# A change to a kernel

A Trainium2 kernel in raw Bass. Each change is traced through the code before it is run; then its result is given, and at the end why.

## The inputs

From the reference program:

~~~python
kernel_name = 'mk_vit_tower_d1_tok_img1024_r4_604493'
~~~

The reference program's inputs, by name, type and shape:

~~~text
x: float32 [8, 3, 256, 256]
L0_tok_scharr: float32 [2, 1, 3, 3]
L0_attn_Wq: float32 [256, 256]
L0_attn_bq: float32 [256]
L0_attn_Wk: float32 [256, 256]
L0_attn_bk: float32 [256]
L0_attn_Wv: float32 [256, 256]
L0_attn_bv: float32 [256]
L0_ffn_Wg: float32 [8, 256]
L0_ffn_W1: float32 [8, 1024, 256]
L0_ffn_b1: float32 [8, 1024]
L0_ffn_Wo: float32 [256, 512]
L0_ffn_bo: float32 [256]
~~~

## The kernel

This version passes the check below. Parts that the changes do not touch are left out, as marked.

~~~python
from contextlib import ExitStack
import concourse.bass as bass
from concourse import mybir
F32 = mybir.dt.float32
F32R = mybir.dt.float32r
BF16 = mybir.dt.bfloat16
I32 = mybir.dt.int32
U32 = mybir.dt.uint32
ALU = mybir.AluOpType
ACT = mybir.ActivationFunctionType
AX = mybir.AxisListType
# ... lines 12 to 17 stand in the diff
HEAD = SIZE // 16
EXPERTS, TOP = 8, 2
H = 512
KH = H // P
REGION = IMAGES * SIZE + P
MAX_TILES = (IMAGES * SIZE * TOP + EXPERTS * (P - 1)) // P
LEAST_TILES = IMAGES * SIZE * TOP // P
ROWS = (EXPERTS + 1) * REGION
# ... lines 26 to 32 stand in the diff
def shape_constants():
    import numpy as np
    c = np.zeros((P, C_ALL), np.float32)
    r = np.arange(P)
    c[:, C_ID:C_ID + P] = np.eye(P)
    c[:, C_UP:C_UP + P] = r[:, None] == r[None, :] - 1
    c[:, C_DOWN:C_DOWN + P] = r[:, None] == r[None, :] + 1
    c[:, C_MASK:C_MASK + P] = np.where(r[:, None] // HEAD == r[None, :] // HEAD, 0.0, NEVER)
    c[:, C_BEFORE:C_BEFORE + P] = r[:, None] < r[None, :]
    c[:, C_IOTA:C_IOTA + EXPERTS] = np.arange(EXPERTS)
# ... lines 43 to 55 stand in the diff
    def overlaid(whole, *parts):
        with nc.sbuf_tensor(whole[0], [P, whole[1]], whole[2]) as tensor:
            pass
        tensors = [sb(name, [P, words], dt) for name, words, dt in parts]
        rest = whole[1] - sum(words for _, words, _ in parts)
        sb(f"{whole[0]}_rest", [P, rest])
# ... lines 62 to 76 stand in the diff
    GW = SIZE + 2
    gray_hi = w1_lo[:, LAST:LAST + 2 * GW].rearrange("p (t c) -> p t c", t=2)
    gray_lo = w1_lo[:, LAST + 2 * GW:LAST + 4 * GW].rearrange("p (t c) -> p t c", t=2)
    halo_in = w1_lo[0:9, LAST + 4 * GW:LAST + 4 * GW + 2 * SIZE].rearrange("p (t c) -> p t c", t=2)
    halo_w = w1_hi[0:9, LAST:LAST + 4 * P].rearrange("p (t k o) -> p t k o", t=2, k=2)
    front_w, _, late_1 = overlaid(("front_w", 6 * 2 * P + 2 * 2 * KD * D, F32R), ("below", 2 * KH * D, F32R), ("late_1", 2 * H, F32))
# ... lines 83 to 88 left out
    shared = sb("shared", [P, EXPERTS * 2 * H])
    xs_img = shared[:, 0:3072].rearrange("p (b c t w) -> p b c t w", b=2, c=3, t=2)
    gray = shared[:, 3072:3584].rearrange("p (t w) -> p t w", t=2)
    xn1 = shared[:, 3584:4096].rearrange("p (t w) -> p t w", t=2)
    stage = shared[:, 4096:7168].rearrange("p (b w) -> p b w", b=NS)
# ... lines 94 to 118 stand in the diff
    sumT = [a.rearrange("p (g k t) -> p g k t", g=2, k=KH) for a in (front_w[:, 2 * KH * D:2 * KH * D + 2 * H], xT[:, :])]
    cst = sb("cst", [P, C_UP])
    ident = cst[:, C_ID:C_ID + P]
    before = sb("before", [P, P], BF16)
    ones = sb("ones", [P, P], BF16)
    bv_all = sb("bv_all", [P, D])
    bo_all = sb("bo_all", [P, D])
# ... lines 126 to 131 left out
    mv = sb("mv", [P, 2, 2, 2])
    vare = sb("vare", [P, 2, 2])
    rstd = sb("rstd", [P, 2, 2])
    neg_half = sb("neg_half", [P, 2])
# ... lines 136 to 147 left out
    best_f = sb("best_f", [P, 2, TOP])
    chosen_all = sb("chosen_all", [P, TILES, TOP, EXPERTS], BF16)
# ... lines 150 to 152 left out
    weight = sb("weight", [P, TILES * TOP])
    wsum = sb("wsum", [P, 2])
    place = sb("place", [P, 2, EXPERTS])
# ... lines 156 to 177 stand in the diff
    ps_conv = bank[0:2]
    ps_xT, ps_q, ps_k, ps_v, ps_s, ps_pv = bank[2:8]
    ps_rank, ps_xn2T, ps_gate, ps_pT = ps_q, ps_k, ps_s, ps_pv
# ... lines 181 to 184 left out
    ps_y = bank[0:2]
    S = {n: sem(n) for n in (
        "consts_in taps_in halo_taps_in qkv_in small_in regions_zeroed pads_set bf_set "
        "before_made bands_made bands_split halo_made qkv_hi qkv_split band_hi "
        "gray_first gray_made gray_hi_made gray_split conv_done edge_made h_made "
# ... lines 190 to 198 stand in the diff
    stage_in = [sem(f"stage_in{i}") for i in range(NS)]
    scattered = [sem(f"scattered{i}") for i in range(2)]
# ... lines 201 to 207 stand in the diff
    CHUNKS = EXPERTS * KD
    EARLY = IMAGES
    def live(u):
        return 0 <= u < IMAGES
    def three(k_range):
# ... lines 213 to 221 stand in the diff
    def _(sp):
        def load_image(u):
            if u >= 2:
                sp.wait_ge(S["gray_made"], u - 1)
            sp.dma_start(xs_img[:, u % 2], x[u].rearrange("c (t p) w -> p c t w", p=P)).then_inc(x_in[u % 2], 16)
        sp.dma_start(cst[:, :], consts[:, 0:C_UP]).then_inc(S["consts_in"], 16)
        sp.dma_start(early, consts[:, C_UP:C_ALL]).then_inc(S["consts_in"], 16)
        load_image(0)
        sp.dma_start(stage_qkv[:, 0], wqT.rearrange("(k p) e -> p k e", p=P)).then_inc(S["qkv_in"], 16)
        sp.dma_start(stage_qkv[:, 1], wkT.rearrange("(k p) e -> p k e", p=P)).then_inc(S["qkv_in"], 16)
        sp.dma_start(stage_qkv[:, 2], wvT.rearrange("(k p) e -> p k e", p=P)).then_inc(S["qkv_in"], 16)
# ... lines 233 to 241 stand in the diff
        def load_chunk(c):
            if c == 2:
                sp.wait_ge(S["qkv_split"], 3)
            if c >= NS:
                sp.wait_ge(S["w1_lo_made"], c - NS + 1)
# ... lines 247 to 260 left out
        for s in range(STEPS):
            if live(s - 4):
                u = s - 4
                sp.wait_ge(S["res_made"], 2 * (u + 1))
# ... lines 265 to 274 left out
            if s == IMAGES:
                sp.wait_ge(S["xT_done"], IMAGES)
                sp.wait_ge(S["h_made"], 2 * IMAGES)
                sp.wait_ge(S["w1_lo_made"], EARLY)
# ... lines 279 to 284 left out
        u = IMAGES - 1
        sp.wait_ge(S["res_made"], 2 * (u + 1))
        sp.dma_start(resid[u * SIZE:(u + 1) * SIZE, :].rearrange("(t p) w -> p t w", p=P),
                             h_all[:, u % 4]).then_inc(res_stored[u % 4], 16)
# ... lines 289 to 328 stand in the diff
    def _(act):
        act.dma_start(taps[:, :], scharr.rearrange("k o a b -> (k o a b)").partition_broadcast(P)).then_inc(S["taps_in"], 16)
        for c in range(3):
            with nc.allow_non_contiguous_dma(reason="18 values"):
                act.dma_start(htap[3 * c:3 * c + 3, 0, :], scharr.rearrange("k o a b -> b (k o a)")).then_inc(S["halo_taps_in"], 16)
        def gray_first(u):
# ... lines 335 to 337 left out
            act.activation(gray, xs_img[:, u % 2, 0], ACT.Copy, scale=GRAY[0]).then_inc(S["gray_first"], 1)
        def gray_high(u):
# ... lines 340 to 342 left out
            act.activation(gray_hi[:, :, 1:1 + SIZE], gray, ACT.Copy).then_inc(S["gray_hi_made"], 1)
# ... lines 344 to 350 left out
        def split_high(c, staged, ready, loads):
            act.wait_ge(ready, loads)
            act.activation(w1_hi[:, c * 2 * H:(c + 1) * 2 * H], staged, ACT.Copy).then_inc(S["w1_hi_made"], 1)
        def split_late(c):
            split_high(c, late[(c - EARLY) % 2], late_in[(c - EARLY) % 2], 16 * ((c - EARLY) // 2 + 1))
        gray_first(0)
        act.wait_ge(S["bands_made"], 6)
        act.activation(band[:, 0], band_raw, ACT.Copy).then_inc(S["band_hi"], 1)
        gray_high(0)
        act.dma_start(bv_all[:, :], bv.partition_broadcast(P)).then_inc(S["small_in"], 16)
        act.dma_start(bo_all[:, :], bo.partition_broadcast(P)).then_inc(S["small_in"], 16)
# ... lines 362 to 430 left out
        def e_high(j, p, first=False):
            act.wait_ge(S["e_T"], j + 1)
# ... lines 433 to 436 left out
        def e_sigmoid(j, p, first=False):
            act.wait_ge(S["e_b_made"], j + 1)
            if not first:
                act.wait_ge(S["e_out_made"], j - 1)
            act.activation(e_sig[:, p], e_b[:, p], ACT.Sigmoid).then_inc(S["e_sig_made"], 1)
        e_high(0, 0, True)
        e_high(1, 1, True)
        act.wait_ge(res_stored[3], 16 * IMAGES // 4)
# ... lines 445 to 447 left out
        def two_tiles(i):
            e_high(2 * i + 1, 1)
            e_sigmoid(2 * i, 0)
            e_high(2 * i + 2, 0)
            e_sigmoid(2 * i + 1, 1)
# ... lines 453 to 463 stand in the diff
            if not first:
# ... lines 465 to 485 stand in the diff
        def split_low(c, staged):
            pool.wait_ge(S["w1_hi_made"], c + 1)
            cols = slice(c * 2 * H, (c + 1) * 2 * H)
            pool.tensor_tensor(w1_lo[:, cols], staged, w1_hi[:, cols].bitcast(F32), ALU.subtract)\
                .then_inc(S["w1_lo_made"], 1)
        steps = 0
        def inverse_deviation(norm, u, moments, made):
            nonlocal steps
            pool.wait_ge(S[moments], u + 1)
            pool.tensor_scalar(vare[:, norm], mv[:, norm, :, 1], EPS_LN, None, ALU.add).then_inc(S["pool_step"], 1)
            steps += 1
            pool.wait_ge(S["pool_step"], steps)
            pool.tensor_tensor(rstd[:, norm], vare[:, norm], neg_half[:, :], ALU.pow).then_inc(S[made], 1)
        pool.memset(neg_half[:, :], -0.5).then_inc(S["pool_step"], 1)
        steps += 1
        pool.wait_ge(S["pool_step"], steps)
        def scatter(u):
            pool.wait_ge(S["places_made"], u + 1)
            for t in range(2):
                for k in range(TOP):
                    pool.indirect_dma_start(
                        rows_in, bass.IndirectOffsetOnAxis(ap=place_i[:, 2 * u + t, k:k + 1], axis=0),
                        xn2[:, u % 2, t, :], None).then_inc(scattered[u % 2], 16)
        def load_late(c):
            pool.dma_start(late[(c - EARLY) % 2], w1_chunk(c)).then_inc(late_in[(c - EARLY) % 2], 16)
        for s in range(STEPS):
# ... lines 512 to 515 left out
            if s == IMAGES + 1:
                pool.wait_ge(S["pv_done"], IMAGES)
                pool.wait_ge(S["v_done"], IMAGES)
                load_late(EARLY)
                load_late(EARLY + 1)
            if live(s - 3) and not live(s):
                scatter(s - 3)
            if live(s):
# ... lines 524 to 555 stand in the diff
        def mark(ins):
            nonlocal steps
            steps += 1
            ins.then_inc(S["dve_step"], 1)
        def settle():
            dve.wait_ge(S["dve_step"], steps)
        def step(ins):
            mark(ins)
            settle()
# ... lines 565 to 574 left out
        for dy, diagonal in ((0, early[:, 0:P]), (1, ident), (2, early[:, P:2 * P])):
            for k in range(2):
                for dx in range(3):
                    w = taps[:, 9 * k + 3 * dy + dx:9 * k + 3 * dy + dx + 1]
                    b = band_raw[:, 3 * k + dx, :]
                    if dy == 0:
                        last = dve.tensor_scalar(b, diagonal, w, None, ALU.mult)
                    else:
                        last = dve.scalar_tensor_tensor(b, diagonal, w, b, ALU.mult, ALU.add)
                    if dy == 2:
                        last.then_inc(S["bands_made"], 1)
# ... lines 586 to 599 left out
        dve.tensor_tensor(band[:, 1], band_raw, band[:, 0].bitcast(F32), ALU.subtract).then_inc(S["bands_split"], 1)
# ... lines 601 to 617 left out
        def moments(norm, made):
            settle()
            for t in range(2):
                last = dve.bn_aggr(mv[:, norm, t, :], stats[:, norm, t, :])
            last.then_inc(S[made], 1)
# ... lines 623 to 629 stand in the diff
            dve.wait_ge(S["edge_made"], 2 * u + t + 1)
            if u >= 4:
                dve.wait_ge(res_stored[u % 4], 16 * (u // 4))
            dve.tensor_tensor(h_all[:, u % 4, t], edge[:, t, 0], edge[:, t, 1], ALU.add).then_inc(S["h_made"], 1)
# ... lines 634 to 650 left out
        def top_best():
            settle()
            for t in range(2):
                last = dve.max(best[:, t, :], gprob[:, t, :])
            mark(last)
        def top_which():
            settle()
            for t in range(2):
                last = dve.max_index(best_at[:, t, :], best[:, t, :], gprob[:, t, :])
            mark(last)
            mark(dve.tensor_tensor(den[:, :], best[:, :, 0], best[:, :, 1], ALU.add))
        def top_which_f():
            settle()
            mark(dve.tensor_copy(best_f[:, :, :], best_at[:, :, 0:TOP]))
            mark(dve.tensor_scalar(den[:, :], den[:, :], EPS_TOP, None, ALU.add))
        def top_chosen(u):
            settle()
            iota = cst[:, C_IOTA:C_IOTA + EXPERTS].unsqueeze(1).unsqueeze(1).broadcast_to([P, 2, TOP, EXPERTS])
# ... lines 669 to 674 stand in the diff
                mark(dve.tensor_copy(earlier[:, 0, :], earlier[:, 2, :]))
            settle()
            mark(dve.tensor_tensor(hit[:, :, :], chosen_all[:, 2 * u:2 * u + 2, 0, :], chosen_all[:, 2 * u:2 * u + 2, 1, :], ALU.add))
            mark(dve.tensor_tensor(weights_at(u), best[:, :, 0:TOP], pairs(den, TOP), ALU.mult))
# ... lines 679 to 681 left out
        def top_all(u):
            settle()
            dve.tensor_tensor(earlier[:, 2, :], earlier[:, 1, :], hit[:, 1, :], ALU.add).then_inc(S["hits_made"], 1)
# ... lines 685 to 688 left out
        def add_bias(u):
            settle()
            h = h_all[:, u % 4]
            for t in range(2):
                dve.scalar_tensor_tensor(h[:, t], bo_all[:, :], wsum[:, t:t + 1], h[:, t],
                                         ALU.mult, ALU.add).then_inc(S["res_made"], 1)
# ... lines 695 to 705 left out
        for s in range(STEPS):
# ... lines 707 to 775 left out
            if live(s - 1):
# ... lines 777 to 780 left out
                for t in range(2):
                    last = dve.tensor_tensor_reduce(masked[:, t], ps_s[:, t * P:(t + 1) * P], cst[:, C_MASK:C_MASK + P],
                                                    1.0, NEVER, ALU.add, ALU.max, smax[:, t:t + 1])
                step(last)
                dve.tensor_scalar(nsmax[:, :], smax[:, :], -1.0, None, ALU.mult).then_inc(S["masked_made"], 1)
# ... lines 786 to 791 left out
            if live(s - 1):
# ... lines 793 to 797 left out
                dve.tensor_tensor(v_sb, ps_v[:, :].rearrange("p (t e) -> p t e", t=2),
                                  bv_all[:, :].unsqueeze(1).broadcast_to([P, 2, D]), ALU.add).then_inc(S["v_made"], 1)
            if gated and new:
                topk_places(s - 3)
        dve.wait_ge(S["count_done"], 1)
        rows_of_expert = ps_count
        dve.tensor_tensor(pad_f[:, :], rows_of_expert[0:1], cst[0:1, C_BASE:C_BASE + EXPERTS], ALU.add)
        step(dve.tensor_scalar(tiles_i[:, 0], rows_of_expert, float(P - 1), None, ALU.add))
        dve.tensor_copy(pad_i[:, :], pad_f[:, :]).then_inc(S["pads_set"], 1)
        add_bias(IMAGES - 1)
# ... lines 808 to 821 stand in the diff
        dve.tensor_scalar(tab_w[:, :], need, float(KD), None, ALU.add)
# ... lines 823 to 845 stand in the diff
            off = dve.value_load(tab_b[0:1, ds(j, 1)], min_val=0, max_val=(EXPERTS - 1) * 2 * H)
            dve.wait_ge(S["e_b_done"], j + 1)
            if not first:
                dve.wait_ge(S["e_sig_made"], j - 1)
            dve.tensor_tensor(e_b[:, p], ps_b[p][:, :], b1_all[:, ds(off + H, H)], ALU.add).then_inc(S["e_b_made"], 1)
            dve.wait_ge(S["e_a_done"], j + 1)
            dve.tensor_tensor(e_a[:, p], ps_a[p][:, :], b1_all[:, ds(off, H)], ALU.add).then_inc(S["e_a_read"], 1)
            dve.wait_ge(S["e_a_read"], j + 1)
# ... lines 854 to 862 stand in the diff
        def two_tiles(i):
            e_low(2 * i + 1, 1)
# ... lines 865 to 910 stand in the diff
            pe.wait_ge(S["gray_split"], u + 1)
            if u >= 1:
                pe.wait_ge(S["edge_made"], 2 * u + t - 1)
            for k in range(2):
                dst = ps_conv[t][:, k * SIZE:(k + 1) * SIZE]
# ... lines 916 to 921 left out
                last = pe.matmul(dst, halo_w[:, t, k, :], halo_in[:, t, :], start=False, stop=True)
            last.then_inc(S["conv_done"], 1)
        def project(u, w, ps, done):
            for m in range(KD):
                for n, (g, f, k) in enumerate(three(range(KD))):
                    last = pe.matmul(ps[:, m * SIZE:(m + 1) * SIZE], wqkv[w][:, g, k, m * P:(m + 1) * P],
                                     xT_f[:, f, k, :], start=(n == 0), stop=(n == 3 * KD - 1))
            last.then_inc(S[done], 1)
        def gate(u):
            pe.wait_ge(S["xn2T_made"], u + 1)
            pe.wait_ge(S["masked_made"], min(u + 2, IMAGES))
            for t in range(2):
                for k in range(KD):
                    last = pe.matmul(ps_gate[:, t * EXPERTS:(t + 1) * EXPERTS], xn2T[:, k, t * P:(t + 1) * P],
                                     wg_sb[:, k, :], start=(k == 0), stop=(k == KD - 1))
            last.then_inc(S["gate_done"], 1)
        def attend(u):
            pe.wait_ge(S["pT_made"], u + 1)
            pe.wait_ge(S["v_made"], u + 1)
            for t in range(2):
                last = pe.matmul(ps_pv[:, t * D:(t + 1) * D], probsT[:, t], v_sb[:, t], start=True, stop=True)
# ... lines 943 to 952 left out
        for s in range(STEPS):
            if live(s):
                conv(s, 0)
            if live(s - 1):
# ... lines 957 to 960 left out
                for k in range(KD):
                    for t in range(2):
                        last = pe.transpose(ps_xT[:, k * SIZE + t * P:k * SIZE + (t + 1) * P],
# ... lines 964 to 967 left out
            if live(s - 2):
# ... lines 969 to 972 left out
                for t in range(2):
                    last = pe.transpose(ps_pT[:, t * P:(t + 1) * P], probs[:, t], ident)
# ... lines 975 to 981 left out
            if live(s - 1):
# ... lines 983 to 993 left out
                for t in range(2):
                    for n, (g, f, k) in enumerate(three(range(KD))):
                        last = pe.matmul(ps_v[:, t * D:(t + 1) * D], xT_f[:, g, k, t * P:(t + 1) * P],
# ... lines 997 to 1004 left out
                for t in range(2):
                    for m in range(KD):
                        last = pe.matmul(ps_s[:, t * P:(t + 1) * P], qT[:, m, t * P:(t + 1) * P],
# ... lines 1008 to 1011 left out
            if live(s - 2):
# ... lines 1013 to 1016 left out
                for k in range(KD):
                    for t in range(2):
                        last = pe.transpose(ps_xn2T[:, k * SIZE + t * P:k * SIZE + (t + 1) * P],
# ... lines 1020 to 1022 left out
        def e_transpose(j, p, loaded, first=False):
# ... lines 1024 to 1026 left out
            for k in range(KD):
                last = pe.transpose(ps_et[p][:, k * P:(k + 1) * P], e_in[:, p, k * P:(k + 1) * P], ident)
# ... lines 1029 to 1031 left out
        def e_product(j, p, need, first=False):
# ... lines 1033 to 1035 left out
            for ps, col, done, read in ((ps_b[p], H, "e_b_done", "e_b_made"), (ps_a[p], 0, "e_a_done", "e_a_read")):
                if not first:
                    pe.wait_ge(S[read], j - 1)
                for n, (g, f, k) in enumerate(three(range(KD))):
                    last = pe.matmul(ps[:, :], xT_e[:, p, g, k, :], (w1_hi, w1_lo)[f][:, ds(off + k * 2 * H + col, H)],
# ... lines 1041 to 1048 left out
        with pe.Fori(1, MAX_TILES // 2) as i:
            need = [chunks_for(2 * i + p) for p in range(2)]
# ... lines 1051 to 1055 left out
        def c_transpose(t, b, p, first=False):
# ... lines 1057 to 1059 left out
            for k in range(KH):
                last = pe.transpose(ps_ct[p][:, k * P:(k + 1) * P], weighed[:, b, k * P:(k + 1) * P], ident)
            last.then_inc(S["c_T"], 1)
        def c_product(t, p, first=False):
            pe.wait_ge(S["c_split"], t + 1)
            if not first:
                pe.wait_ge(S["c_out"], t - 1)
            for n, (g, f, k) in enumerate(three(range(KH))):
                last = pe.matmul(ps_y[p][:, 0:D], sumT[p][:, g, k, :], wo_h[:, f, k, :],
                                 start=(n == 0), stop=(n == 3 * KH - 1))
            last.then_inc(S["c_y"], 1)
        pe.wait_ge(S["wo_split"], 1)
# ... lines 1072 to 1084 left out
def kernel(x, L0_tok_scharr, L0_attn_Wq, L0_attn_bq, L0_attn_Wk, L0_attn_bk, L0_attn_Wv, L0_attn_bv,
# ... lines 1086 to 1089 left out
    def laid(a, *axes):
        a = np.asarray(a)
        return np.ascontiguousarray(a.transpose(*axes) if axes else a)
    arrays = {
        "x": laid(x), "scharr": laid(L0_tok_scharr),
# ... lines 1095 to 1101 stand in the diff
    out = nc.dram_tensor("out", (TILES * P, D), mb.dt.float32, kind="ExternalOutput").ap()
    build(nc, out=out, **aps)
    r = run_bass_kernel_spmd(nc, [arrays], core_ids=[0])
    return r.results[0]["out"].reshape(IMAGES, SIZE, D)
~~~

## The check

Each version is built for the chip and then run in the instruction-level simulator with its race detector on. The run must end, and the outputs must be finite and agree with the reference within bounds. A version can fail by a data race, a semaphore race, a deadlock, NaN or inf, wrong values, a read of memory that it has not written, or a refusal by the build. The simulator fills memory that was never written with NaN and refuses most reads of bytes that still belong to an earlier tile.

## Change 1, to the kernel above

~~~diff
--- before.py
+++ after.py
@@ -12,6 +12,7 @@
 P = 128
 IMAGES, CHANNELS, SIZE = 8, 3, 256
 D = 256
+ROW = D + 2
 KD = D // P
 TILES_IN_IMAGE = SIZE // P
 TILES = IMAGES * TILES_IN_IMAGE
@@ -26,7 +27,7 @@
 EPS_LN, EPS_TOP = 1e-5, 1e-9
 GRAY = (0.2989, 0.587, 0.114)
 NEVER = -3.0e38
-C_ID, C_MASK, C_IOTA, C_BASE, C_SEL, C_TILE = 0, 128, 256, 264, 272, 274
+C_ID, C_MASK, C_IOTA, C_BASE, C_SEL, C_TOKEN, C_TILE = 0, 128, 256, 264, 272, 274, 276
 C_UP = C_TILE + MAX_TILES
 C_DOWN, C_BEFORE = C_UP + P, C_UP + 2 * P
 C_ALL = C_UP + 3 * P
@@ -43,13 +44,21 @@
     c[:, C_BASE:C_BASE + EXPERTS] = np.arange(EXPERTS) * REGION
     c[:9, C_SEL] = [1, 1, 1, 0, 0, 0, 1, 1, 1]
     c[:9, C_SEL + 1] = [0, 0, 0, 1, 1, 1, 0, 0, 0]
+    c[:, C_TOKEN:C_TOKEN + 2] = TOP * (r[:, None] + P * np.arange(2)[None, :])
     c[:, C_TILE:C_TILE + MAX_TILES] = np.arange(MAX_TILES)
     return c
-def build(nc, x, scharr, wqT, wkT, wvT, bq, bk, bv, wgT, w1T, b1, woT, bo, consts, zeros, out):
+def pad_rows():
+    import numpy as np
+    n = (EXPERTS + MAX_TILES - LEAST_TILES) * P
+    rows = np.zeros((n, ROW), np.float32)
+    rows[:, D] = -1
+    rows[:, D + 1] = TOP * IMAGES * SIZE - 1 + np.arange(n)
+    return rows
+def build(nc, x, scharr, wqT, wkT, wvT, bq, bk, bv, wgT, w1T, b1, woT, bo, consts, pads, out):
     ctx = ExitStack()
     with ctx:
-        _build(nc, ctx, x, scharr, wqT, wkT, wvT, bq, bk, bv, wgT, w1T, b1, woT, bo, consts, zeros, out)
-def _build(nc, ctx, x, scharr, wqT, wkT, wvT, bq, bk, bv, wgT, w1T, b1, woT, bo, consts, zeros, out):
+        _build(nc, ctx, x, scharr, wqT, wkT, wvT, bq, bk, bv, wgT, w1T, b1, woT, bo, consts, pads, out)
+def _build(nc, ctx, x, scharr, wqT, wkT, wvT, bq, bk, bv, wgT, w1T, b1, woT, bo, consts, pads, out):
     ds = bass.ds
     def sb(name, shape, dt=F32):
         return ctx.enter_context(nc.sbuf_tensor(name, shape, dt))
@@ -62,16 +71,19 @@
         return tensor, *tensors
     def sem(name):
         return ctx.enter_context(nc.semaphore(name))
-    rows_in = nc.dram_tensor("rows_in", (ROWS, D), F32, kind="Internal").ap()
-    rows_gated = nc.dram_tensor("rows_gated", (2 * MAX_TILES * P, H), F32, kind="Internal").ap()
+    rows_in = nc.dram_tensor("rows_in", (ROWS, ROW), F32, kind="Internal").ap()
+    rows_gated = nc.dram_tensor("rows_gated", (TOP * IMAGES * SIZE + (EXPERTS + MAX_TILES - LEAST_TILES) * P, H), F32,
+                               kind="Internal").ap()
     resid = nc.dram_tensor("resid", (TILES * P, D), F32, kind="Internal").ap()
     WE = KD * 2 * H
     LAST = (EXPERTS - 1) * WE
     NB = 4
-    w1_hi, top1, res_in = overlaid(("w1_hi", EXPERTS * WE, F32R), ("top1", TILES * H, F32), ("res_in", TILES * D, F32))
-    w1_lo, top2, result_all, weighed_all = overlaid(
-        ("w1_lo", EXPERTS * WE, F32R), ("top2", TILES * H, F32), ("result", NB * D, F32), ("weighed", NB * H, F32))
-    assert TILES * (H + D) <= LAST and TILES * H + NB * (H + D) <= LAST
+    w1_hi, gated_even, res_mid = overlaid(("w1_hi", EXPERTS * WE, F32R), ("gated_even", TILES * H, F32),
+                                          ("res_mid", (TILES - 2 * NB) * D, F32))
+    w1_lo, gated_odd, result_all, weighed_all = overlaid(
+        ("w1_lo", EXPERTS * WE, F32R), ("gated_odd", TILES * H, F32), ("result", NB * D, F32), ("weighed", NB * H, F32))
+    SUM_AT = TILES * H + NB * (H + D)
+    assert TILES * H + (TILES - 2 * NB) * D <= LAST and SUM_AT + 2 * H <= LAST
     result = result_all[:, :].rearrange("p (b d) -> p b d", b=NB)
     weighed = weighed_all[:, :].rearrange("p (b h) -> p b h", b=NB)
     GW = SIZE + 2
@@ -94,29 +106,33 @@
     stage_qkv = shared[:, 6656:8192].rearrange("p (w k e) -> p w k e", w=3, k=KD)
     edge = shared[:, 7168:8192].rearrange("p (t k w) -> p t k w", t=2, k=2)
     b1_all = shared[:, :]
-    work = sb("work", [P, 5888])
+    work = sb("work", [P, 5896])
     h_all = work[:, 0:2048].rearrange("p (b t w) -> p b t w", b=4, t=2)
-    xn2 = work[:, 2048:3072].rearrange("p (b t w) -> p b t w", b=2, t=2)
-    xn2T = work[:, 3072:3584].rearrange("p (k n) -> p k n", k=KD)
-    qT = work[:, 3584:4096].rearrange("p (k n) -> p k n", k=KD)
-    kT = work[:, 4096:4608].rearrange("p (k n) -> p k n", k=KD)
-    v_sb = work[:, 4608:5120].rearrange("p (t w) -> p t w", t=2)
-    masked = work[:, 5120:5376].rearrange("p (t w) -> p t w", t=2)
-    probs = work[:, 5376:5632].rearrange("p (t w) -> p t w", t=2)
-    probsT = work[:, 5632:5888].rearrange("p (t w) -> p t w", t=2)
+    xn2 = work[:, 2048:2048 + 4 * ROW].rearrange("p (b t w) -> p b t w", b=2, t=2)
+    xn2T = work[:, 3080:3592].rearrange("p (k n) -> p k n", k=KD)
+    qT = work[:, 3592:4104].rearrange("p (k n) -> p k n", k=KD)
+    kT = work[:, 4104:4616].rearrange("p (k n) -> p k n", k=KD)
+    v_sb = work[:, 4616:5128].rearrange("p (t w) -> p t w", t=2)
+    masked = work[:, 5128:5384].rearrange("p (t w) -> p t w", t=2)
+    probs = work[:, 5384:5640].rearrange("p (t w) -> p t w", t=2)
+    probsT = work[:, 5640:5896].rearrange("p (t w) -> p t w", t=2)
     band_raw = work[:, 2048:2048 + 6 * P].rearrange("p (q o) -> p q o", q=6)
-    late = (work[:, 4608:4608 + 2 * H], late_1[:, :])
+    late = (work[:, 4616:4616 + 2 * H], late_1[:, :])
     early = work[:, 2816:2816 + 3 * P]
-    wo_raw = work[:, 4608:4608 + KH * D].rearrange("p (k e) -> p k e", k=KH)
-    e_in = work[:, 0:2 * D].rearrange("p (b d) -> p b d", b=2)
-    e_b = work[:, 512:512 + 2 * H].rearrange("p (b h) -> p b h", b=2)
-    e_sig = work[:, 1536:1536 + 2 * H].rearrange("p (b h) -> p b h", b=2)
-    e_a = work[:, 2560:2560 + 2 * H].rearrange("p (b h) -> p b h", b=2)
-    e_out = work[:, 3584:3584 + 2 * H].rearrange("p (b h) -> p b h", b=2)
+    wo_raw = work[:, 4616:4616 + KH * D].rearrange("p (k e) -> p k e", k=KH)
+    e_in = work[:, 0:2 * ROW].rearrange("p (b d) -> p b d", b=2)
+    e_b = work[:, 520:520 + 2 * H].rearrange("p (b h) -> p b h", b=2)
+    e_sig = work[:, 1544:1544 + 2 * H].rearrange("p (b h) -> p b h", b=2)
+    e_a = work[:, 2568:2568 + 2 * H].rearrange("p (b h) -> p b h", b=2)
+    e_out = work[:, 3592:3592 + 2 * H].rearrange("p (b h) -> p b h", b=2)
+    tile_expert = work[:, 5640:5640 + MAX_TILES]
+    real_i, real_at = (work[0:1, 5680 + n * 2:5682 + n * 2].bitcast(I32) for n in range(2))
+    e_goal, e_to = work[:, 5684:5686], work[:, 5686:5688].bitcast(I32)
+    res_first, res_last = late_1[:, :], work[:, 4616:4616 + NB * D]
     xT = sb("xT", [P, 2 * KD * SIZE], F32R)
     xT_f = xT[:, :].rearrange("p (g k n) -> p g k n", g=2, k=KD)
     xT_e = xT[:, :].rearrange("p (b g k n) -> p b g k n", b=2, g=2, k=KD)
-    sumT = [a.rearrange("p (g k t) -> p g k t", g=2, k=KH) for a in (front_w[:, 2 * KH * D:2 * KH * D + 2 * H], xT[:, :])]
+    sumT = [a.rearrange("p (g k t) -> p g k t", g=2, k=KH) for a in (w1_lo[:, SUM_AT:SUM_AT + 2 * H], xT[:, :])]
     cst = sb("cst", [P, C_UP])
     ident = cst[:, C_ID:C_ID + P]
     before = sb("before", [P, P], BF16)
@@ -156,22 +172,16 @@
     placed = sb("placed", [P, 2, TOP, EXPERTS])
     place_f = sb("place_f", [P, 2, TOP])
     place_i = sb("place_i", [P, TILES, TOP], I32)
-    gated_i = sb("gated_i", [P, TILES, TOP], I32)
     tiles_i = sb("tiles_i", [P, 2, EXPERTS], I32)
     tiles_f = sb("tiles_f", [P, EXPERTS])
     one8 = sb("one8", [P, EXPERTS])
     ends = sb("ends", [P, EXPERTS])
-    shift = sb("shift", [P, EXPERTS])
-    shifts = work[:, 4328:4328 + TILES * TOP * EXPERTS].rearrange("p (n e) -> p n e", e=EXPERTS)
-    shift_of = work[:, 4296:4328]
-    passed, passed_n = (work[0:1, 3072 + n * 512:3072 + n * 512 + MAX_TILES * EXPERTS].rearrange("p (j e) -> p j e", e=EXPERTS)
+    passed, passed_n = (work[:, 3080 + n * 512:3080 + n * 512 + MAX_TILES * EXPERTS].rearrange("p (j e) -> p j e", e=EXPERTS)
                         for n in range(2))
-    expert_of, start_of, tiles_in, rows_before, need = (work[0:1, 4096 + n * 40:4096 + n * 40 + MAX_TILES] for n in range(5))
+    start_of, tiles_in, rows_before, need = (work[0:1, 4104 + n * 40:4104 + n * 40 + MAX_TILES] for n in range(4))
     tab_row = sb("tab_row", [1, MAX_TILES], I32)
     tab_w = sb("tab_w", [1, MAX_TILES], I32)
     tab_b = sb("tab_b", [1, MAX_TILES], I32)
-    tab_out = work[0:1, 5632:5632 + MAX_TILES].bitcast(I32)
-    real_i, real_at = (work[0:1, 5672 + n * 2:5674 + n * 2].bitcast(I32) for n in range(2))
     pad_f = sb("pad_f", [1, EXPERTS])
     pad_i = sb("pad_i", [1, EXPERTS], I32)
     bank = [ctx.enter_context(nc.psum_tensor(f"bank{i}", [P, 512], F32)) for i in range(8)]
@@ -190,9 +200,9 @@
         "mv1_made rstd1_made xn1_made xT_done xT_hi_made xT_split q_done k_done v_done q_made k_made v_made "
         "s_done masked_made probs_made pT_done pT_made pv_done srec_made h2_made mv2_made rstd2_made xn2_made "
         "xn2T_done xn2T_made gate_done logit_made gexp_made hits_made rank_done rank_read places_made "
-        "res_made gated_places_made out_rows_made count_done tables_made padded b1_in wo_in wo_hi wo_split w1_hi_made w1_lo_made "
+        "res_made count16_made count_done tables_made padded b1_in wo_in wo_hi wo_split w1_hi_made w1_lo_made "
         "e_T e_hi e_split e_b_done e_a_done e_b_made e_sig_made e_a_read e_out_made "
-        "c_res c_first c_sum c_T c_hi c_split c_y c_out dve_step pool_step").split()}
+        "res_first_in res_mid_in res_last_in c_first c_sum c_T c_hi c_split c_y c_out dve_step pool_step").split()}
     x_in = [sem(f"x_in{i}") for i in range(2)]
     late_in = [sem(f"late_in{i}") for i in range(2)]
     halo_moved = [sem(f"halo_moved{i}") for i in range(2)]
@@ -201,7 +211,7 @@
     res_stored = [sem(f"res_stored{i}") for i in range(4)]
     e_loaded = [sem(f"e_loaded{i}") for i in range(2)]
     e_stored = [sem(f"e_stored{i}") for i in range(2)]
-    c_loaded = [[sem(f"c_loaded{k}_{i}") for i in range(NB)] for k in range(TOP)]
+    c_loaded = [sem(f"c_loaded{i}") for i in range(NB)]
     c_stored = [sem(f"c_stored{i}") for i in range(NB)]
     block = ctx.enter_context(nc.Block())
     STEPS = IMAGES + 3
@@ -213,9 +223,12 @@
         return [(g, f, k) for k in k_range for g, f in ((0, 0), (0, 1), (1, 0))]
     def w1_chunk(c):
         return w1T[(c % KD) * P:(c % KD + 1) * P, c // KD, :]
+    def gated_at(i, b):
+        return (gated_even, gated_odd)[b % 2], (NB // 2 * i + b // 2) * TOP * H
+    WO_PAIR = MAX_TILES // 4
     def zero_behind(queue, e):
         r = queue.value_load(pad_i[0:1, e:e + 1], min_val=0, max_val=ROWS - P)
-        queue.dma_start(rows_in[ds(r, P), :], zeros[:, 0:D]).then_inc(S["padded"], 16)
+        queue.dma_start(rows_in[ds(r, P), :], pads[e * P:(e + 1) * P, :]).then_inc(S["padded"], 16)
     def weight_of(t, k):
         return weight[:, ds(TOP * t + k, 1)]
     @block.sync
@@ -233,9 +246,7 @@
         load_image(1)
         def zero_region(n):
             r = EXPERTS * REGION + n * P
-            sp.dma_start(rows_in[r:r + P, :], zeros[:, 0:D]).then_inc(S["regions_zeroed"], 16)
-            r = (LEAST_TILES + n) * P
-            sp.dma_start(rows_gated[r:r + P, :], zeros).then_inc(S["regions_zeroed"], 16)
+            sp.dma_start(rows_in[r:r + P, :], pads[(EXPERTS + n) * P:(EXPERTS + n + 1) * P, :]).then_inc(S["regions_zeroed"], 16)
         def load_b1(experts):
             for e in experts:
                 sp.dma_start(b1_all[:, e * 2 * H:(e + 1) * 2 * H], b1[e].partition_broadcast(P)).then_inc(S["b1_in"], 16)
@@ -289,40 +300,60 @@
         sp.wait_ge(S["tables_made"], 1)
         for n in range(2):
             sp.wait_ge(scattered[n], 16 * 4 * IMAGES // 2)
-        sp.wait_ge(S["regions_zeroed"], 16 * 2 * (MAX_TILES - LEAST_TILES))
+        sp.wait_ge(S["regions_zeroed"], 16 * (MAX_TILES - LEAST_TILES))
         sp.wait_ge(S["padded"], 16 * EXPERTS)
         for n in range(3):
             sp.wait_ge(res_stored[n], 16 * IMAGES // 4)
+        def load_residual(start, end, place, signal):
+            sp.dma_start(place.rearrange("p (t d) -> p t d", d=D),
+                         resid[start * P:end * P, :].rearrange("(t p) d -> p t d", p=P)).then_inc(S[signal], 16)
         def load_rows(j, p):
             r = sp.value_load(tab_row[0:1, ds(j, 1)], min_val=0, max_val=ROWS - P)
             sp.dma_start(e_in[:, p, :], rows_in[ds(r, P), :]).then_inc(e_loaded[p], 16)
-        def store_rows(j, p):
-            r = sp.value_load(tab_out[0:1, ds(j, 1)], min_val=0, max_val=(2 * MAX_TILES - 1) * P)
-            sp.wait_ge(S["e_out_made"], j + 1)
-            sp.dma_start(rows_gated[ds(r, P), :], e_out[:, p, :]).then_inc(e_stored[p], 16)
         load_rows(0, 0)
         load_rows(1, 1)
-        sp.wait_ge(S["e_T"], 1)
+        sp.wait_ge(S["e_split"], 1)
         load_rows(2, 0)
-        sp.wait_ge(S["out_rows_made"], 1)
-        LOOPED = (MAX_TILES - 3) // 2
-        WO_AT = 2 * LOOPED // 3
-        for start, end in ((0, WO_AT), (WO_AT, LOOPED)):
+        WO_AT, RES_AT = (MAX_TILES - 3) // 6, (MAX_TILES - 3) // 3
+        for start, end in ((0, WO_AT), (WO_AT, RES_AT), (RES_AT, (MAX_TILES - 3) // 2)):
+            if start == WO_AT:
+                sp.wait_ge(S["w1_lo_made"], CHUNKS)
+                sp.dma_start(wo_raw, woT.rearrange("(k p) e -> p k e", p=P)).then_inc(S["wo_in"], 16)
+                load_residual(0, NB, res_first, "res_first_in")
+            if start == RES_AT:
+                sp.wait_ge(S["wo_split"], 1)
+                load_residual(TILES - NB, TILES, res_last, "res_last_in")
             with sp.Fori(start, end) as i:
                 for p in range(2):
-                    sp.wait_ge(S["e_T"], 2 * i + p + 2)
+                    sp.wait_ge(S["e_split"], 2 * i + p + 2)
                     load_rows(2 * i + p + 3, 1 - p)
-                    store_rows(2 * i + p, p)
-            if start == 0:
-                sp.wait_ge(S["w1_lo_made"], CHUNKS)
-                sp.dma_start(wo_raw, woT.rearrange("(k p) e -> p k e", p=P)).then_inc(S["wo_in"], 16)
-        for j in range(2 * LOOPED, MAX_TILES):
-            store_rows(j, j % 2)
-        with sp.Fori(0, TILES // NB) as i:
+        sp.wait_ge(S["count16_made"], 1)
+        counts = [sp.value_load(real_at[0:1, p:p + 1], min_val=16 * (LEAST_TILES // 2), max_val=16 * (MAX_TILES + 1) // 2)
+                  for p in range(2)]
+        for p in range(2):
+            sp.wait_ge(e_stored[p], counts[p])
+        def load_gated(i, b, first=False):
+            if not first:
+                sp.wait_ge(c_loaded[b], 16 * i)
+            rows, at = gated_at(i, b)
+            r = TOP * P * (NB * i + b)
+            sp.dma_start(rows[:, ds(at, TOP * H)],
+                         rows_gated[ds(r, TOP * P), :].rearrange("(p k) h -> p (k h)", k=TOP)).then_inc(c_loaded[b], 16)
+        def store_result(i, b):
+            sp.wait_ge(S["c_out"], NB * i + b + 1)
+            sp.dma_start(out[ds((NB * i + b) * P, P), :], result[:, b, :]).then_inc(c_stored[b], 16)
+        for b in range(NB):
+            load_gated(0, b, True)
+        load_residual(NB, TILES - NB, res_mid[:, :], "res_mid_in")
+        for b in range(NB):
+            load_gated(1, b)
+        with sp.Fori(0, TILES // NB - 2) as i:
             for b in range(NB):
-                t = NB * i + b
-                sp.wait_ge(S["c_out"], t + 1)
-                sp.dma_start(out[ds(t * P, P), :], result[:, b, :]).then_inc(c_stored[b], 16)
+                store_result(i, b)
+                load_gated(i + 2, b)
+        with sp.Fori(TILES // NB - 2, TILES // NB) as i:
+            for b in range(NB):
+                store_result(i, b)
         for b in range(NB):
             sp.wait_ge(c_stored[b], 16 * TILES // NB)
     @block.scalar
@@ -453,11 +484,12 @@
         for c in range(EARLY + 3, CHUNKS):
             two_tiles(c - EARLY - 2)
             split_late(c)
-        with act.Fori(CHUNKS - EARLY - 2, MAX_TILES // 2 - 1) as i:
+        with act.Fori(CHUNKS - EARLY - 2, WO_PAIR) as i:
             two_tiles(i)
         act.wait_ge(S["wo_in"], 16)
         act.activation(wo_h[:, 0], wo_raw, ACT.Copy).then_inc(S["wo_hi"], 1)
-        two_tiles(MAX_TILES // 2 - 1)
+        with act.Fori(WO_PAIR, MAX_TILES // 2) as i:
+            two_tiles(i)
         e_sigmoid(MAX_TILES - 1, 0)
         def c_high(t, p, first=False):
             act.wait_ge(S["c_T"], t + 1)
@@ -465,21 +497,22 @@
                 act.wait_ge(S["c_y"], t - 1)
             act.activation(sumT[p][:, 0], ps_ct[p][:, :].rearrange("p (k n) -> p k n", k=KH), ACT.Copy)\
                .then_inc(S["c_hi"], 1)
-        def c_first(t, b, at16):
-            act.wait_ge(c_loaded[0][b], at16)
-            act.activation(top1[:, ds(t * H, H)], top1[:, ds(t * H, H)], ACT.Copy, scale=weight_of(t, 0)).then_inc(S["c_first"], 1)
-        c_first(0, 0, 16)
+        def c_first(i, b):
+            t = NB * i + b
+            act.wait_ge(c_loaded[b], 16 * i + 16)
+            rows, at = gated_at(i, b)
+            act.activation(rows[:, ds(at, H)], rows[:, ds(at, H)], ACT.Copy, scale=weight_of(t, 0)).then_inc(S["c_first"], 1)
+        c_first(0, 0)
         for t in range(NB):
-            c_first(t + 1, (t + 1) % NB, 16 * ((t + 1) // NB + 1))
+            c_first((t + 1) // NB, (t + 1) % NB)
             c_high(t, t % 2, t < 2)
         with act.Fori(1, TILES // NB - 1) as i:
             for b in range(NB):
-                t = NB * i + b
-                c_first(t + 1, (b + 1) % NB, 16 * i + 16 * ((b + 1) // NB + 1))
-                c_high(t, b % 2)
+                c_first(i + (b + 1) // NB, (b + 1) % NB)
+                c_high(NB * i + b, b % 2)
         for t in range(TILES - NB, TILES):
             if t + 1 < TILES:
-                c_first(t + 1, (t + 1) % NB, 16 * ((t + 1) // NB + 1))
+                c_first((t + 1) // NB, (t + 1) % NB)
             c_high(t, t % 2)
     @block.gpsimd
     def _(pool):
@@ -524,32 +557,19 @@
                 inverse_deviation(0, s, "mv1_made", "rstd1_made")
             if s < EARLY:
                 split_low(s, stage[:, s % NS, :])
-        for c in range(EARLY, CHUNKS):
+        def split_late(c):
             split_low(c, late[(c - EARLY) % 2])
             if c + 2 < CHUNKS:
                 pool.wait_ge(S["w1_lo_made"], c + 1)
                 load_late(c + 2)
-        pool.wait_ge(S["gated_places_made"], 1)
-        counts = [pool.value_load(real_at[0:1, p:p + 1], min_val=16 * (LEAST_TILES // 2), max_val=16 * (MAX_TILES + 1) // 2)
-                  for p in range(2)]
-        for p in range(2):
-            pool.wait_ge(e_stored[p], counts[p])
-            pool.tensor_tensor(vare[:, p], neg_half[:, :], neg_half[:, :], ALU.add)
-        def load_residual(q):
-            if q > 0:
-                pool.wait_ge(S["c_res"], 16 * q)
-            pool.dma_start(res_in[:, q * NB * D:(q + 1) * NB * D].rearrange("p (t d) -> p t d", t=NB),
-                           resid[q * NB * P:(q + 1) * NB * P, :].rearrange("(t p) d -> p t d", p=P)).then_inc(S["c_res"], 16)
-        for t in range(TILES):
-            if t >= NB:
-                for k in range(TOP):
-                    pool.wait_ge(c_loaded[k][t % NB], 16 * (t // NB))
-            for k, rows in enumerate((top1, top2)):
-                pool.indirect_dma_start(
-                    rows[:, t * H:(t + 1) * H], None, rows_gated[0:MAX_TILES * P, :],
-                    bass.IndirectOffsetOnAxis(ap=gated_i[:, t, k:k + 1], axis=0)).then_inc(c_loaded[k][t % NB], 16)
-            if t % NB == NB // 2:
-                load_residual(t // NB)
+        for c in range(EARLY, EARLY + 3):
+            split_late(c)
+        for j in range(MAX_TILES):
+            pool.wait_ge(S["e_out_made"], j + 1)
+            pool.indirect_dma_start(rows_gated, bass.IndirectOffsetOnAxis(ap=e_to[:, j % 2:j % 2 + 1], axis=0),
+                                    e_out[:, j % 2, :], None).then_inc(e_stored[j % 2], 16)
+            if j % 2 and EARLY + 3 + j // 2 < CHUNKS:
+                split_late(EARLY + 3 + j // 2)
     @block.vector
     def _(dve):
         steps = 0
@@ -623,7 +643,7 @@
         def normalise(norm, dst, rows, u, have, made):
             dve.wait_ge(S[have], u + 1)
             for t in range(2):
-                last = dve.tensor_scalar(dst[:, t, :], rows[:, t, :], mv[:, norm, t, 0:1], rstd[:, norm, t:t + 1],
+                last = dve.tensor_scalar(dst[:, t, 0:D], rows[:, t, :], mv[:, norm, t, 0:1], rstd[:, norm, t:t + 1],
                                          ALU.subtract, ALU.mult)
             last.then_inc(S[made], 1)
         def edge_sum(u, t):
@@ -669,6 +689,8 @@
             mark(dve.tensor_tensor(chosen_all[:, 2 * u:2 * u + 2], iota,
                                    best_f[:, :, :].unsqueeze(3).broadcast_to([P, 2, TOP, EXPERTS]), ALU.is_equal))
             mark(dve.reciprocal(den[:, :], den[:, :]))
+            dve.tensor_copy(xn2[:, u % 2, :, D], best_f[:, :, 0])
+            dve.tensor_scalar(xn2[:, u % 2, :, D + 1], cst[:, C_TOKEN:C_TOKEN + 2], float(TOP * u * SIZE), None, ALU.add)
         def top_hit(u):
             if u >= 1:
                 dve.wait_ge(S["rank_done"], u)
@@ -808,14 +830,15 @@
         step(dve.tensor_scalar(tiles_i[:, 1], tiles_i[:, 0], P.bit_length() - 1, None, ALU.logical_shift_right))
         step(dve.tensor_copy(tiles_f[:, :], tiles_i[:, 1]))
         step(dve.tensor_tensor_scan(ends[:, :], one8[:, :], tiles_f[:, :], 0.0, ALU.mult, ALU.add))
-        whole = [1, MAX_TILES, EXPERTS]
-        tile_no = cst[0:1, C_TILE:C_TILE + MAX_TILES]
+        whole = [P, MAX_TILES, EXPERTS]
+        tile_no = cst[:, C_TILE:C_TILE + MAX_TILES]
         step(dve.tensor_tensor(passed, tile_no.unsqueeze(2).broadcast_to(whole),
-                               ends[0:1, :].unsqueeze(1).broadcast_to(whole), ALU.is_ge))
-        step(dve.tensor_tensor(passed_n, passed, tiles_f[0:1, :].unsqueeze(1).broadcast_to(whole), ALU.mult))
-        step(dve.tensor_reduce(expert_of, passed, AX.X, ALU.add))
-        step(dve.tensor_reduce(start_of, passed_n, AX.X, ALU.add))
-        step(dve.tensor_tensor(tiles_in, tile_no, start_of, ALU.subtract))
+                               ends[:, :].unsqueeze(1).broadcast_to(whole), ALU.is_ge))
+        step(dve.tensor_tensor(passed_n, passed, tiles_f[:, :].unsqueeze(1).broadcast_to(whole), ALU.mult))
+        step(dve.tensor_reduce(tile_expert, passed, AX.X, ALU.add))
+        expert_of = tile_expert[0:1, :]
+        step(dve.tensor_reduce(start_of, passed_n[0:1], AX.X, ALU.add))
+        step(dve.tensor_tensor(tiles_in, tile_no[0:1], start_of, ALU.subtract))
         step(dve.tensor_scalar(rows_before, tiles_in, float(P), None, ALU.mult))
         dve.scalar_tensor_tensor(tab_row[:, :], expert_of, float(REGION), rows_before, ALU.mult, ALU.add)
         step(dve.tensor_scalar(need, expert_of, float(EXPERTS - 1), float(KD), ALU.min, ALU.mult))
@@ -823,23 +846,17 @@
         dve.tensor_scalar(tab_b[:, :], expert_of, float(EXPERTS - 1), float(2 * H), ALU.min, ALU.mult)\
            .then_inc(S["tables_made"], 1)
         dve.wait_ge(S["tables_made"], 1)
-        step(dve.tensor_scalar(start_of, expert_of, float(EXPERTS), float(MAX_TILES * P), ALU.is_ge, ALU.mult))
-        dve.scalar_tensor_tensor(tab_out[:, :], tile_no, float(P), start_of, ALU.mult, ALU.add).then_inc(S["out_rows_made"], 1)
-        step(dve.tensor_tensor(shift[:, :], ends[:, :], tiles_f[:, :], ALU.subtract))
-        step(dve.scalar_tensor_tensor(shift[:, :], shift[:, :], float(P), cst[:, C_BASE:C_BASE + EXPERTS], ALU.mult, ALU.subtract))
-        each = [P, TILES * TOP, EXPERTS]
-        step(dve.tensor_tensor(shifts, chosen_all[:, :, :, :].rearrange("p t k e -> p (t k) e"),
-                               shift[:, :].unsqueeze(1).broadcast_to(each), ALU.mult))
-        step(dve.tensor_reduce(shift_of, shifts, AX.X, ALU.add))
-        dve.tensor_tensor(gated_i[:, :, :].rearrange("p t k -> p (t k)"), place_i[:, :, :].rearrange("p t k -> p (t k)"),
-                          shift_of, ALU.add)
         dve.tensor_scalar(real_i[:, 0:1], ends[0:1, EXPERTS - 1:EXPERTS], 1.0, None, ALU.add)
         step(dve.tensor_copy(real_i[:, 1:2], ends[0:1, EXPERTS - 1:EXPERTS]))
         dve.tensor_scalar(real_at[:, :], real_i[:, :], 1, 4, ALU.logical_shift_right, ALU.logical_shift_left)\
-           .then_inc(S["gated_places_made"], 1)
+           .then_inc(S["count16_made"], 1)
         dve.wait_ge(S["b1_in"], 16 * EXPERTS)
-        def e_low(j, p):
+        def e_low(j, p, first=False):
             dve.wait_ge(S["e_hi"], j + 1)
+            if not first:
+                dve.wait_ge(S["e_out_made"], j - 1)
+            dve.scalar_tensor_tensor(e_goal[:, p:p + 1], e_in[:, p, D:D + 1], tile_expert[:, ds(j, 1)], e_in[:, p, D + 1:D + 2],
+                                     ALU.not_equal, ALU.add)
             dve.tensor_tensor(xT_e[:, p, 1], ps_et[p][:, 0:KD * P].rearrange("p (k n) -> p k n", k=KD),
                               xT_e[:, p, 0].bitcast(F32), ALU.subtract).then_inc(S["e_split"], 1)
         def e_gate(j, p, stored, first=False):
@@ -854,9 +871,11 @@
             dve.wait_ge(S["e_sig_made"], j + 1)
             if not first:
                 dve.wait_ge(e_stored[p], stored)
+            dve.wait_ge(S["e_split"], j + 1)
+            dve.tensor_copy(e_to[:, p:p + 1], e_goal[:, p:p + 1])
             dve.tensor_tensor(e_out[:, p], e_a[:, p], e_sig[:, p], ALU.mult).then_inc(S["e_out_made"], 1)
-        e_low(0, 0)
-        e_low(1, 1)
+        e_low(0, 0, True)
+        e_low(1, 1, True)
         e_gate(0, 0, 0, True)
         e_low(2, 0)
         e_gate(1, 1, 0, True)
@@ -865,46 +884,48 @@
             e_gate(2 * i, 0, 16 * i)
             e_low(2 * i + 2, 0)
             e_gate(2 * i + 1, 1, 16 * i)
-        with dve.Fori(1, MAX_TILES // 2 - 1) as i:
+        with dve.Fori(1, WO_PAIR) as i:
             two_tiles(i)
         dve.wait_ge(S["wo_hi"], 1)
         dve.tensor_tensor(wo_h[:, 1], wo_raw, wo_h[:, 0].bitcast(F32), ALU.subtract).then_inc(S["wo_split"], 1)
-        two_tiles(MAX_TILES // 2 - 1)
+        with dve.Fori(WO_PAIR, MAX_TILES // 2) as i:
+            two_tiles(i)
         e_gate(MAX_TILES - 1, 0, 16 * (MAX_TILES // 2))
-        def c_sum(t, b, loaded):
-            dve.wait_ge(c_loaded[1][b], loaded)
-            dve.wait_ge(S["c_first"], t + 1)
-            at = ds(t * H, H)
-            dve.scalar_tensor_tensor(weighed[:, b], top2[:, at], weight_of(t, 1), top1[:, at], ALU.mult, ALU.add)\
-               .then_inc(S["c_sum"], 1)
+        def c_sum(i, b):
+            dve.wait_ge(c_loaded[b], 16 * i + 16)
+            dve.wait_ge(S["c_first"], NB * i + b + 1)
+            rows, at = gated_at(i, b)
+            dve.scalar_tensor_tensor(weighed[:, b], rows[:, ds(at + H, H)], weight_of(NB * i + b, 1), rows[:, ds(at, H)],
+                                     ALU.mult, ALU.add).then_inc(S["c_sum"], 1)
         def c_low(t, p):
             dve.wait_ge(S["c_hi"], t + 1)
             dve.tensor_tensor(sumT[p][:, 1], ps_ct[p][:, :].rearrange("p (k n) -> p k n", k=KH),
                               sumT[p][:, 0].bitcast(F32), ALU.subtract).then_inc(S["c_split"], 1)
-        def c_result(t, b, turn, first=False):
-            dve.wait_ge(S["c_y"], t + 1)
-            dve.wait_ge(S["c_res"], turn)
+        def c_result(i, b, rows, signal, first=False):
+            dve.wait_ge(S["c_y"], NB * i + b + 1)
+            dve.wait_ge(S[signal], 16)
             if not first:
-                dve.wait_ge(c_stored[b], turn - 16)
-            dve.tensor_tensor(result[:, b], ps_y[b % 2][:, 0:D], res_in[:, ds(t * D, D)], ALU.add).then_inc(S["c_out"], 1)
-        c_sum(0, 0, 16)
+                dve.wait_ge(c_stored[b], 16 * i)
+            dve.tensor_tensor(result[:, b], ps_y[b % 2][:, 0:D], rows, ALU.add).then_inc(S["c_out"], 1)
+        LAST_GROUP = TILES // NB - 1
+        c_sum(0, 0)
         for t in range(NB + 1):
-            c_sum(t + 1, (t + 1) % NB, 16 * ((t + 1) // NB + 1))
+            c_sum((t + 1) // NB, (t + 1) % NB)
             c_low(t, t % 2)
             if t >= 1:
-                c_result(t - 1, t - 1, 16, True)
-        with dve.Fori(1, TILES // NB - 1) as i:
+                c_result(0, t - 1, res_first[:, (t - 1) * D:t * D], "res_first_in", True)
+        with dve.Fori(1, LAST_GROUP) as i:
             for b in range(NB):
-                t = NB * i + b + 1
-                c_sum(t + 1, (b + 2) % NB, 16 * i + 16 * ((b + 2) // NB + 1))
-                c_low(t, (b + 1) % 2)
-                c_result(t - 1, b, 16 * i + 16)
-        for t in range(TILES - NB + 1, TILES):
+                c_sum(i + (b + 2) // NB, (b + 2) % NB)
+                c_low(NB * i + b + 1, (b + 1) % 2)
+                c_result(i, b, res_mid[:, ds((NB * i + b - NB) * D, D)], "res_mid_in")
+        for b in range(NB):
+            t = NB * LAST_GROUP + b + 1
             if t + 1 < TILES:
-                c_sum(t + 1, (t + 1) % NB, 16 * ((t + 1) // NB + 1))
-            c_low(t, t % 2)
-            c_result(t - 1, (t - 1) % NB, 16 * ((t - 1) // NB + 1))
-        c_result(TILES - 1, NB - 1, 16 * (TILES // NB))
+                c_sum((t + 1) // NB, (t + 1) % NB)
+            if t < TILES:
+                c_low(t, t % 2)
+            c_result(LAST_GROUP, b, res_last[:, b * D:(b + 1) * D], "res_last_in")
     @block.tensor
     def _(pe):
         def conv(u, t):
@@ -1095,7 +1116,7 @@
         "wqT": laid(L0_attn_Wq, 1, 0), "wkT": laid(L0_attn_Wk, 1, 0), "wvT": laid(L0_attn_Wv, 1, 0),
         "bq": laid(L0_attn_bq), "bk": laid(L0_attn_bk), "bv": laid(L0_attn_bv),
         "wgT": laid(L0_ffn_Wg, 1, 0), "w1T": laid(L0_ffn_W1, 2, 0, 1), "b1": laid(L0_ffn_b1),
-        "woT": laid(L0_ffn_Wo, 1, 0), "bo": laid(L0_ffn_bo), "consts": shape_constants(), "zeros": np.zeros((P, H), np.float32),
+        "woT": laid(L0_ffn_Wo, 1, 0), "bo": laid(L0_ffn_bo), "consts": shape_constants(), "pads": pad_rows(),
     }
     nc = bacc.Bacc("TRN2", target_bir_lowering=False, num_devices=1)
     aps = {n: nc.dram_tensor(n, a.shape, mb.dt.from_np(a.dtype), kind="ExternalInput").ap() for n, a in arrays.items()}
~~~

### Trace

1. The diff, in order.
 - Rows become ROW=258 wide. `C_TOKEN` and `pad_rows` are new, and `zeros` becomes `pads`.
 - `rows_gated` is resized; `gated_even`, `gated_odd`, `res_mid` and `SUM_AT` are laid over w1_hi and w1_lo.
 - `work` is shifted and holds `tile_expert`, `real_i`, `e_goal`, `e_to` and `res_last`; `res_first` is `late_1[:, :]`. `sumT[0]` moves to w1_lo.
 - gated_i, shift and tab_out go. Semaphores: count16_made, three res_*_in, one c_loaded per b.
 - SP: row loads wait on e_split; SP loads residuals and gated rows.
 - ACT and DVE move the Wo split to pair 9. Pool scatters expert output through `e_to`.
 - DVE writes the two id columns, computes `e_goal` and `e_to`, and has a new final phase.

2. Sizes. MAX_TILES=5112//128=39, LEAST_TILES=32, TILES=16, ROWS=19584, LAST=7*2048=14336. rows_gated has 4096+15*128=6016 rows. Pad ids run from 4095 to 4095+1919=6014. For a pad row column D is -1, so `not_equal` adds 1 and the goals are 4096 to 6015: in bounds and unique.

3. Real rows. For token n the column D+1 is 2*(r+128t)+512u=2n. Column D holds best_f[.,0]. In the first-choice expert's tile `not_equal` gives 0, so row 2n; in the second-choice tile it gives 1, so row 2n+1. `"(p k) h -> p (k h)"` puts 2n at `at` and 2n+1 at `at+H`, matching weights k=0 and k=1. The values close.

4. Id columns and scatter: can `scatter(u)` read column D before it is written? The writes are on DVE in `top_chosen(u)`, behind a settle on best_f, and ahead of the DVE instructions leading to `places_made`. VectorE is strict FIFO, so the later increment covers them. The guard against the scatter of u-2 lies with the omitted normalise caller, which already has to protect the same buffer; the new columns are written after that normalise.

5. `work` overlaps. e_b ends at 520+1024=1544, while `h_all` buffer 3 starts at 1536. Does `e_b[:, 1]` overwrite words that the store of image 7 still reads? DVE first writes it in `e_gate(1,1,...)`, after `e_gate(0,...)` waited for `e_sig_made` 1. ACT waits `res_stored[3]` at 32 before its sigmoids. That wait closes the eight words. e_in ends at 516. e_out ends at 4616, late[0] at 5640, tile_expert at 5679, real_* at 5684, e_to at 5688. `passed` at 3080:3392 and 3592:3904 covers all partitions of xn2T and qT, whose readers precede `count_done`.

6. e_goal and e_to. `e_low(j)` waits `e_out_made` at j-1, so `e_to`'s copy of tile j-2 has finished. The copy for j waits `e_split` j+1, which follows the e_goal write on the same FIFO. The store reads e_to[p] after `e_out_made` j+1; the rewrite at j+2 is behind `e_stored[p]`. For j=2 that is 16, for j=38 it is 16*19=304. One store per parity is in flight, so no partial counts mix.

7. SP row loads. `load_rows(2i+p+3, 1-p)` waits e_split 2i+p+2, the last reader of tile 2i+p+1. First: tile 3 waits 2. Middle, i=6: tile 15 waits 14. Last, i=17, p=1: tile 38 waits 37. All 39 tiles are loaded.

8. Chunks and Wo as a deadlock question. Pool splits 8, 9 and 10, then chunk 11+j//2 after the stores of j=1,3,5,7,9. SP reaches WO_AT=6 after loading tile 14 and waits for 16 chunks, needing tile 9's store issued and, for ACT's high chunk 15, tile 12 loaded. ACT produces high chunk 11 after two_tiles(1), and DVE's e_gate(3) needs store 1, issued before pool's chunk 11. ACT and DVE both turn to Wo after pair 8, tile 18 at most; SP at RES_AT=12 has loaded tile 26. This progresses.

9. Reuse of w1. SP waits for the real stores before gated loads. Tail tiles use expert 7's area from 14336; SUM_AT+1024=11264+1024=12288 and gated plus res_mid end at 10240, both below it. `c_loaded[b]` carries one DMA at a time: the load for i waits 16*i.

10. New DMA operands. gated_even, gated_odd and res_mid are declared F32, as is `work`, so their SP loads do not change dtype. `res_first` is different. The declaration is `("late_1", 2 * H, F32R)`, and `res_first, res_last = late_1[:, :], work[...]` has no bitcast. The load is `sp.dma_start(place.rearrange(...), resid[...])` with `resid` F32. So an F32 source meets an F32R destination on the SP queue.

11. Is this the same legality as before? The old writer of late_1 as `late[1]` was `pool.dma_start(late[...], w1_chunk(c))`, on the Pool queue. The Trainium skill's DMA page, under SWDGE vs HWDGE, says that a float32r destination always counts as a cast, that casting DMAs may be issued only from GpSimd, and that the restriction is enforced at build time. `load_residual(0, NB, res_first, "res_first_in")` is issued from SP, whose DMAs are HWDGE.

12. Could an omitted line make late_1 F32? Lines 83 to 88 are left out; the printed uses say `late_1[:, :]`, and the printed declaration is F32R. `wo_raw` and `res_last` are plain F32 slices and are fine. DVE reading late_1 as an addend would be ordinary.

13. Weighing. The routing, the semaphore counts and the overlays close; the tightest, the eight shared words of e_b and h_all, closes on the `res_stored[3]` wait through `e_sig_made`. What remains is the SP load into an F32R tensor, independent of schedule and met while the program is being built. The forecast is a refusal by the build at the residual load into `res_first`; the doubt is how the omitted lines and the builder treat that view.

Verdict before the run: the build refuses it (chance of passing: 24 in 100).

### Result

The version passed the check.

## Why change 1 passed

A near version read memory that it had not written, or went out of bounds:

~~~text
RuntimeError: Attempt to read data for sbuf tensor late_1 (id: 17) accessed memory that's potentially conflicting with
  - front_w (line 66, 
~~~

From that version to this one:

~~~diff
--- before.py
+++ after.py
@@ -83,5 +83,6 @@
     w1_lo, gated_odd, result_all, weighed_all = overlaid(
         ("w1_lo", EXPERTS * WE, F32R), ("gated_odd", TILES * H, F32), ("result", NB * D, F32), ("weighed", NB * H, F32))
-    assert TILES * (H + D) <= LAST and TILES * H + NB * (H + D) <= LAST
+    SUM_AT = TILES * H + NB * (H + D)
+    assert TILES * H + (TILES - 2 * NB) * D <= LAST and SUM_AT + 2 * H <= LAST
     result = result_all[:, :].rearrange("p (b d) -> p b d", b=NB)
     weighed = weighed_all[:, :].rearrange("p (b h) -> p b h", b=NB)
@@ -132,5 +133,5 @@
     xT_f = xT[:, :].rearrange("p (g k n) -> p g k n", g=2, k=KD)
     xT_e = xT[:, :].rearrange("p (b g k n) -> p b g k n", b=2, g=2, k=KD)
-    sumT = [a.rearrange("p (g k t) -> p g k t", g=2, k=KH) for a in (front_w[:, 2 * KH * D:2 * KH * D + 2 * H], xT[:, :])]
+    sumT = [a.rearrange("p (g k t) -> p g k t", g=2, k=KH) for a in (w1_lo[:, SUM_AT:SUM_AT + 2 * H], xT[:, :])]
     cst = sb("cst", [P, C_UP])
     ident = cst[:, C_ID:C_ID + P]
~~~

The riskiest place is `res_first = late_1[:, :]`, which now carries residual tiles 0 to 3 from the Wo stage to `c_result(0, ...)`.

`front_w` overlays `below`, `2 * KH * D` = 2048 words, and then `late_1`, 1024 words. So `late_1` is words 2048:3072 of `front_w`. The old `sumT[0]`, `front_w[:, 2 * KH * D:2 * KH * D + 2 * H]`, is exactly that range. In the near version ACT's `c_high(0)` and DVE's `c_low(0)` write it before `c_result(0)` reads `res_first`. The message names a read of `late_1` conflicting with `front_w`. It is cut before naming the instructions, so this pair is likely.

Here `w1_lo[:, SUM_AT:SUM_AT + 2 * H]` is words 11264:12288, past `gated_odd` (8192), `result` (9216) and `weighed` (11264), and below LAST = 14336. Its first write follows `c_first`, which needs `c_loaded`. SP issues those loads only after the `e_stored` counts of the real tiles. Padding tiles still running read expert 7, from 14336 up.

In the passing kernel before the change, the residual sat in `res_in` over w1_hi, and `late_1` was dead by then. The deciding rule, that the simulator refuses most reads of one sbuf tensor's bytes after another sbuf tensor overlaid on them overwrote them, is the checker's message; the ranges come from the code.

On a chip. No chip run of this version is shown, and a pass in the simulator leaves that open.

The trace in hindsight. Steps 10 and 12 went wrong, and step 11 applies a correct rule to their false premise. They give the declaration as `("late_1", 2 * H, F32R)`, but the printed line ends `("late_1", 2 * H, F32))`. Source and destination of the SP load are both F32, so no cast arises, and the skill page's rule on float32r destinations does not apply. The declaration was printed in the kernel listing, so rereading it would have removed the forecast of a refusal.

Step 9 rightly bounded the new `sumT[0]` range at 12288, but stopped there. No step asked why `sumT[0]` left `front_w`, or whether `res_first` shares bytes with anything written before `c_result(0)`. The widths 2048 and 1024 in `overlaid(...)`, set against the removed slice, show the collision at once. Step 5 covered only overlaps inside `work`. The counts in steps 2, 7 and 8 hold on recount.

To carry over. When a change gives an overlaid tensor a longer life, compute its word range in the parent and list every writer of those words through any alias up to its last read. Before applying a DMA cast rule, copy the dtype from the declaration itself.
